# A change to a kernel

A Trainium2 kernel in raw Bass. Each change is traced through the code before it is run; then its result is given, and at the end why.

## The inputs

The reference program's inputs, by name, type and shape:

~~~text
L0_attn_a_x: float32 [2, 2048, 256]
L0_attn_a_gamma: float32 [256]
L0_attn_a_w_qkva: float32 [768, 256]
L0_attn_b_W_q: float32 [256, 1024]
L0_attn_b_W_k: float32 [256, 1024]
L0_attn_b_W_v: float32 [256, 1024]
L0_attn_b_W_o: float32 [1024, 256]
L0_ffn_W1: float32 [1024, 256]
L0_ffn_b1: float32 [1024]
L0_ffn_W2: float32 [256, 1024]
L0_ffn_b2: float32 [256]
~~~

## The kernel

This version passes the check below. Parts that the changes do not touch are left out, as marked.

~~~python
import concourse.bass as bass
from concourse import mybir
from contextlib import ExitStack
FP32 = mybir.dt.float32
FP32R = mybir.dt.float32r
ALU = mybir.AluOpType
ACT = mybir.ActivationFunctionType
START = 1
P = 128
B, T, D = 2, 2048, 256
DC = D // P
BLK = 512
CH = BLK // P
NBLK = T // BLK
TILES = T // P
FF = 1024
FC = FF // P
H, DK = 16, 64
PAIRS = H // 2
SUB = 2 * P
NSUB = T // SUB
GP = 4
UNITS = NSUB * 4
# ... lines 24 to 26 left out
def hybrid_kernel(nc, x_d, gamma_d, wqkva_d, wq_d, wk_d, wv_d, wo_d, w1_d, b1_d, w2_d, b2_d, out_d):
    x_view = x_d.rearrange("b (n p) d -> b p n d", p=P)
    out_view = out_d.rearrange("b (n p) d -> b p n d", p=P)
    wqk_view = [w.rearrange("(k p) c -> p k c", p=P) for w in (wq_d, wk_d)]
    outer = ExitStack()
    with outer:
        def sbuf(stack, name, shape, dtype=FP32):
            return stack.enter_context(nc.sbuf_tensor(name, shape, dtype))
# ... lines 35 to 48 left out
            def sem(name):
                used.append(nc.alloc_semaphore(name))
                return used[-1]
            def sems(name):
                return [sem(f"{name}{b}") for b in range(B)]
# ... lines 54 to 60 left out
        ring_hi = sbuf(outer, "ring_hi", [P, GP * 2 * DC * P], FP32R)
        ring_lo = sbuf(outer, "ring_lo", [P, GP * 2 * DC * P], FP32R)
        b1_sb = sbuf(outer, "b1_sb", [P, FC])
        b2_sb = sbuf(outer, "b2_sb", [P, D])
# ... lines 65 to 68 left out
        ln_rstd = sbuf(outer, "ln_rstd", [P, B, CH])
# ... lines 70 to 73 left out
        bank = [outer.enter_context(nc.psum_tensor(f"bank{i}", [P, BLK], FP32)) for i in range(8)]
        w1t_dram = nc.dram_tensor("w1t_scratch", (P, DC * FF), FP32, kind="Internal").ap()
        w2t_dram = nc.dram_tensor("w2t_scratch", (P, FC * D), FP32, kind="Internal").ap()
        wqk_dram = [nc.dram_tensor(f"wqk_{part}_scratch", (P, PAIRS, 2, DC * P), FP32, kind="Internal").ap()
                    for part in ("hi", "lo")]
# ... lines 79 to 83 left out
        def rows(b, i, c=0, n=1):
            return xres[:, bass.ds((i * CH + (b * TILES + c)) * D, n * D)]
# ... lines 86 to 98 left out
            def dve_statistics(self, dve, b, i, n):
                for c in range(CH):
                    nc.vector.bn_stats(ln_stats[:, b, c, :], rows(b, i, c)).then_inc(self.stats_done[b], 1)
                dve.wait_ge(self.stats_done[b], START + (n + 1) * CH)
                nc.vector.memset(ln_filler[:, :], 0.0)
                for c in range(CH):
                    nc.vector.bn_aggr(ln_moments[:, b, c, :], ln_stats[:, b, c, :]).then_inc(self.moments_done[b], 1)
            def pool_rstd(self, pool, b, n):
                pool.wait_ge(self.moments_done[b], START + (n + 1) * CH)
                nc.gpsimd.tensor_tensor(ln_vare[:, b, :], ln_moments[:, b, :, 1], ln_eps[:, :],
                                        ALU.add).then_inc(self.vare_done[b], 1)
                pool.wait_ge(self.vare_done[b], START + n + 1)
                nc.gpsimd.tensor_tensor(ln_rstd[:, b, :], ln_vare[:, b, :], minus_half[:, :],
                                        ALU.pow).then_inc(self.rstd_done[b], 1)
            def dve_normalise(self, dve, b, i, n, factor):
                dve.wait_ge(self.transposed[b], START + n * DC)
                for c in range(CH):
                    nc.vector.tensor_scalar(self.xn[:, b, c, :], rows(b, i, c), ln_moments[:, b, c, 0:1],
                                            factor[:, b, c:c + 1], ALU.subtract, ALU.mult)\
                        .then_inc(self.normalised[b], 1)
            def pe_transpose(self, pe, b, n, banks):
                pe.wait_ge(self.normalised[b], START + (n + 1) * CH)
                for k in range(DC):
                    for c in range(CH):
                        last = nc.tensor.transpose(bank[banks[k]][:, c * P:(c + 1) * P],
                                                   self.xn[:, b, c, k * P:(k + 1) * P], ident[:, :])
                    last.then_inc(self.transposed[b], 1)
            def act_high(self, act, b, n, banks, scale=None):
                for k in range(DC):
                    act.wait_ge(self.transposed[b], START + n * DC + k + 1)
                    nc.scalar.activation(self.xhi[:, b, k, :], bank[banks[k]][:, :], ACT.Identity,
                                         scale=1.0 if scale is None else scale[:, k:k + 1])\
                        .then_inc(self.high_done[b], 1)
            def dve_low(self, dve, b, n, banks, scale=None):
                for k in range(DC):
                    dve.wait_ge(self.high_done[b], START + n * DC + k + 1)
                    if scale is None:
                        nc.vector.tensor_tensor(self.xlo[:, b, k, :], bank[banks[k]][:, :],
                                                self.xhi[:, b, k, :].bitcast(FP32), ALU.subtract)\
                            .then_inc(self.low_done[b], 1)
                    else:
                        nc.vector.scalar_tensor_tensor(self.xlo[:, b, k, :], bank[banks[k]][:, :],
                                                       scale[:, k:k + 1], self.xhi[:, b, k, :].bitcast(FP32),
                                                       ALU.mult, ALU.subtract).then_inc(self.low_done[b], 1)
        w1t_again = wv_hi[:, :, :]
        w2t_again = wv_lo[:, :, :].rearrange("p a b -> p (a b)").rearrange("p (f d) -> p f d", d=D)
        ln = LayerNorm(outer, semaphores(outer)[1])
# ... lines 146 to 150 left out
        w1t = sbuf(tern, "w1t", [P, DC, FF], FP32R)
        w2t = sbuf(tern, "w2t", [P, FC, D], FP32R)
# ... lines 153 to 155 left out
        with ExitStack() as st:
# ... lines 157 to 189 left out
            XB, KV, AB, QB, YB = (0, 1), (2, 3), 4, 5, (6, 7)
            WAB, SUMB = (2, 3, 4), 6
            WT = 2 * DC * FF // BLK
# ... lines 193 to 242 left out
                def prepare(b, n):
                    ln.pool_rstd(pool, b, n)
                    nc.gpsimd.tensor_tensor(rms_std[:, b, :], ln_moments[:, b, :, 1], plus_half[:, :],
                                            ALU.pow).then_inc(std_done[b], 1)
# ... lines 247 to 321 left out
                def prepare(b, n):
                    if b:
                        pe.wait_ge(ln.low_done[0], START + (n + 1) * DC)
                    else:
                        pe.wait_ge(ln.low_done[1], START + n * DC)
                    ln.pe_transpose(pe, b, n, XB)
# ... lines 328 to 389 left out
            def _(dve):
# ... lines 391 to 470 left out
                for n in range(len(WAB)):
                    dve.wait_ge(wa_high, n + 1)
                    cols = slice(n * D, (n + 1) * D)
                    nc.vector.tensor_tensor(wa_lo[:, :, cols], bank[WAB[n]][:, :].rearrange("p (k d) -> p k d", k=DC),
                                            wa_hi[:, :, cols].bitcast(FP32), ALU.subtract).then_inc(wa_low, 1)
# ... lines 476 to 478 left out
                dve.wait_ge(ln.rstd_done[1], START + NBLK + 1)
                ln.dve_normalise(dve, 1, 0, NBLK, ln_rstd)
# ... lines 481 to 487 stand in the diff
                hid_hi = sbuf(st, f"{tag}_hid_hi", [P, B, FC, BLK], FP32R)
# ... lines 489 to 499 stand in the diff
                block = st.enter_context(nc.Block())
# ... lines 501 to 508 left out
                def to_prepare(b, i, first, last):
# ... lines 510 to 516 stand in the diff
                        return 0, i
                    return None if first else (1, i - 1)
                def split_view(ring, m):
                    return ring[:, m * BLK:(m + 1) * BLK].rearrange("p (n k c) -> p n k c", n=2, k=DC)
                def raw_view(m):
# ... lines 522 to 573 stand in the diff
                                                            split_view(ring_hi, m).bitcast(FP32),
                                                            ALU.subtract).then_inc(raw_low, 1)
                    steps(iteration, lambda: None)(pool)
                @block.tensor
                def _(pe):
                    start_counts(pe, h_ready, out_ready)
                    def up(b, i, f, first):
                        n = b * FC + f
                        if f == 0:
                            pe.wait_ge(ln.low_done[b], START + (n0 + i + 1) * DC)
                        if not first or n > 1:
                            pe.wait_ge(gelu_done, START + i * (2 * FC) + n - 1)
                        for k in range(DC):
                            w = w1t[:, k, f * P:(f + 1) * P]
                            nc.tensor.matmul(bank[HB[f % 2]][:, :], w, ln.xhi[:, b, k, :], start=(k == 0), stop=False)
                            last = nc.tensor.matmul(bank[HB[f % 2]][:, :], w, ln.xlo[:, b, k, :],
                                                    start=False, stop=(k == DC - 1))
                        last.then_inc(h_ready, 1)
                    def down(b, i, part):
                        if part == 0:
                            pe.wait_ge(hlow_done, START + i * (2 * FC) + (b + 1) * FC)
                            pe.wait_ge(x_added[b], START + i * 2)
                        c = part // 2
                        dst = bank[OB[b][c // 2]][:, (c % 2) * D:(c % 2 + 1) * D]
                        for f in range(part % 2 * (FC // 2), (part % 2 + 1) * (FC // 2)):
                            nc.tensor.matmul(dst, hid_hi[:, b, f, c * P:(c + 1) * P], w2t[:, f, :],
                                             start=(f == 0), stop=False)
                            last = nc.tensor.matmul(dst, hid_lo[:, b, f, c * P:(c + 1) * P], w2t[:, f, :],
                                                    start=False, stop=(f == FC - 1))
                        if part % 4 == 3:
                            last.then_inc(out_ready[b], 1)
                    def prepare(b, n):
                        if b:
                            pe.wait_ge(ln.low_done[0], START + (n + 1) * DC)
                        else:
                            pe.wait_ge(ln.low_done[1], START + n * DC)
                        ln.pe_transpose(pe, b, n, XB)
                    def iteration(i, first, last):
                        for b in range(B):
                            target, before = to_prepare(b, i, first, last), former(b, i, first)
                            for f in range(FC):
# ... lines 615 to 617 left out
                                if target and f == 3:
                                    prepare(target[0], target[2])
# ... lines 620 to 627 stand in the diff
                @block.scalar
                def _(act):
                    start_counts(act, gelu_done, hhigh_done)
                    def high(b, i, f):
                        act.wait_ge(gelu_done, START + i * (2 * FC) + b * FC + f + 1)
                        nc.scalar.copy(hid_hi[:, b, f, :], hidden[:, f % 4, :]).then_inc(hhigh_done, 1)
                    def iteration(i, first, last):
                        for b in range(B):
                            target = to_prepare(b, i, first, last)
                            act.wait_ge(out_ready[b], START + i * 2)
                            for f in range(FC):
                                n = b * FC + f
                                act.wait_ge(h_ready, START + i * (2 * FC) + n + 1)
                                if not first or n > 3:
                                    act.wait_ge(hlow_done, START + i * (2 * FC) + n - 3)
                                nc.scalar.activation(hidden[:, f % 4, :], bank[HB[f % 2]][:, :], ACT.Gelu,
                                                     bias=b1_sb[:, f:f + 1]).then_inc(gelu_done, 1)
                                if f:
                                    high(b, i, f - 1)
# ... lines 647 to 661 stand in the diff
                    start_counts(dve, hlow_done, x_added)
                    def add_rows(b, i, j):
                        if j == 0:
                            dve.wait_ge(b2_added[b], START + i + 1)
# ... lines 666 to 668 left out
                    def iteration(i, first, last):
                        for b in range(B):
                            target, before = to_prepare(b, i, first, last), former(b, i, first)
                            if target:
                                tb, block_of_rows, n = target
                                dve.wait_ge(ln.rstd_done[tb], START + n + 1)
                                ln.dve_normalise(dve, tb, block_of_rows, n, ln_rstd)
                            dve.wait_ge(out_ready[b], START + i * 2)
                            for f in range(FC):
# ... lines 678 to 688 stand in the diff
                                    ln.dve_low(dve, tb, n, XB)
                                if before and f == 5:
                                    add_rows(*before, 0)
# ... lines 692 to 722 stand in the diff
            a_ready, a_masked, b_ready, b_masked = sem("C_a"), sem("C_am"), sem("C_b"), sem("C_bm")
            u_ready, ut_done, os_done = sem("C_u"), sem("C_ut"), sem("C_os")
            d_ready, d_added = sem("C_d"), sem("C_da")
            o_ready, o_added, o_high, o_low = sem("C_o"), sem("C_oa"), sem("C_oh"), sem("C_ol")
            u_turned, u_saved, u_landed, urow_done = sem("C_uturned"), sem("C_usaved"), sem("C_uland"), sem("C_urow")
            k_turned, k_saved, k_landed, krow_done = sem("C_kturned"), sem("C_ksaved"), sem("C_kland"), sem("C_krow")
            out_ready, x_added = sem("C_out"), sem("C_xadd")
            SB, CB = (0, 1, 2, 3), (4, 5, 6, 7)
            QKB = (SB[0], CB[0], SB[1], CB[1], CB[2], SB[2], CB[3], SB[3])
            VB = (SB[0], CB[0], SB[1], CB[1])
# ... lines 733 to 738 stand in the diff
            def norm_after(j):
# ... lines 740 to 753 left out
            def _(sp):
# ... lines 755 to 781 left out
                for j in range(UNITS):
# ... lines 783 to 800 left out
                    if j == UNITS - 3:
                        sp.wait_ge(v_ready, 4 * 2 * NSUB)
                        sp.dma_start(wv_hi[:, :, :].rearrange("p a b -> p (a b)").bitcast(FP32), w1t_dram).then_inc(tern_loaded, 16)
# ... lines 804 to 810 stand in the diff
            def _(pool):
                nc.gpsimd.memset(state[:, :, :, :, :], 0.0).then_inc(state_zero, 1)
                nc.gpsimd.memset(causal[:, :], 1.0).then_inc(mask_zero, 1)
                pool.wait_ge(mask_zero, 1)
                nc.gpsimd.affine_select(out=causal[:, :], in_=causal[:, :], compare_op=ALU.is_ge, fill=0.0,
                                        base=0, pattern=[[1, P]], channel_multiplier=-1).then_inc(masks_done, 1)
                for j in range(UNITS + 1):
                    if j:
                        for g in range(2):
                            pool.wait_ge(o_high, 2 * (j - 1) + g + 1)
                            nc.gpsimd.tensor_tensor(ot_lo[:, g, :, :].rearrange("p m t -> p (m t)"), o_sum[:, (j - 1) % 2, g, :],
                                                    ot_hi[:, g, :, :].rearrange("p m t -> p (m t)").bitcast(FP32),
                                                    ALU.subtract).then_inc(o_low, 1)
# ... lines 824 to 829 stand in the diff
                    n, hf = s // 2, s % 2
                    pe.wait_ge(ln.low_done[1], START + (n0 + n // 2 + 1) * DC)
                    for x, part in ((0, 1), (1, 0)):
                        for pp in range(GP):
# ... lines 834 to 836 left out
                            dst = bank[QKB[GP * x + pp]][:, :].rearrange("p (b t) -> p b t", b=B)
# ... lines 838 to 845 left out
                def values(s, banks, banks_free):
# ... lines 847 to 849 left out
                    for m in range(4):
                        b, part = m // 2, m % 2
# ... lines 852 to 891 left out
                def state_change(j):
                    n, c, hf = unit_of(j)
                    pe.wait_ge(urow_done, 2 * (j + 1))
                    for g in range(2):
                        pe.wait_ge(b_masked, 4 * j + g + 1)
                        for m in range(4):
                            p, b = hf * GP + g * 2 + m // 2, m % 2
                            for h in range(2):
                                k = krow[:, j % 2, g, m, half(h)]
                                dst = bank[SB[g]]
# ... lines 902 to 909 left out
                def o_by_scores(j):
# ... lines 911 to 913 left out
                    for g in range(2):
                        for m in range(4):
                            p, b = hf * GP + g * 2 + m // 2, m % 2
                            for h in range(2):
                                last = nc.tensor.matmul(bank[SB[2 + g]][half(1 - h), m * P:(m + 1) * P],
                                                        v_all[:, c, b, p * P + h * DK:p * P + (h + 1) * DK],
                                                        sc_b[:, 2 * g + h, m, :], start=(m == 0), stop=True, skip_group_check=True)
# ... lines 921 to 938 stand in the diff
                            if x < 2 and j - 1 < LAST_STATE:
                                pe.wait_ge(d_added, 2 * (j - 1) + x + 1)
                            elif x >= 2:
                                pe.wait_ge(o_added, 2 * (j - 1) + x - 1)
# ... lines 943 to 957 left out
                    else:
                        if v_set(j) is not None:
                            values(v_set(j), VB, lambda x: free(VB[x]))
                        if norm_after(j):
                            pe.wait_ge(v_done, 4 * (v_set(j) + 1) - 2)
                            ln.pe_transpose(pe, 0, n0 + norm_after(j), XB[0])
                            pe.wait_ge(v_done, 4 * (v_set(j) + 1))
# ... lines 965 to 970 stand in the diff
                            pe.wait_ge(v_done, 4 * (v_set(j) + 1))
                        if norm_after(j):
                            for b in range(B):
                                pe.wait_ge(ln.low_done[b], START + (n0 + norm_after(j) + 1) * DC)
# ... lines 975 to 977 left out
                for j in range(UNITS + 1):
                    if j < UNITS:
# ... lines 980 to 987 left out
                        scores_of(j, lambda g, m, h: kt[half(h), hf * GP + g * 2 + m // 2, m % 2, c, :], pairs_ready, a_ready)
# ... lines 989 to 994 stand in the diff
                        scores_of(j - 1, lambda g, m, h: ut[half(h), g, m, :],
                                  lambda x: pe.wait_ge(a_masked, 4 * j + x + 1) if j < UNITS else None, b_ready)
                    if j < UNITS:
                        pe.wait_ge(krow_done, 2 * (j + 1))
                        u_by_scores(j)
# ... lines 1000 to 1007 stand in the diff
                    act.wait_ge(qk_ready, 8 * s + x + 1)
                    to = (kt, qt)[x // GP]
                    nc.scalar.copy(to[:, s % 2 * GP + x % GP, :, :, :].rearrange("p b c t -> p (b c t)"),
                                   bank[QKB[x]][:, :]).then_inc(qk_done, 1)
# ... lines 1012 to 1014 left out
                        .then_inc(v_done, 1)
# ... lines 1016 to 1021 stand in the diff
                        nc.scalar.copy(rows_tile[:, g, :, :].rearrange("p m (r d) -> p m r d", r=4),
                                       landed_tile[:, :, g, :, :].rearrange("p r m d -> p m r d")).then_inc(done, 1)
                def store_u_rows(j):
                    if j:
                        act.wait_ge(d_ready, 2 * j)
# ... lines 1027 to 1036 left out
                for j in range(UNITS + 1):
# ... lines 1038 to 1048 left out
                    if qk_set(j) is not None:
                        for x in range(8):
                            store_qk(qk_set(j), x)
                            if j and x < 2:
                                high(j - 1, x)
# ... lines 1054 to 1064 stand in the diff
                        if j < LAST_STATE:
# ... lines 1066 to 1071 stand in the diff
                    for x in range(4):
# ... lines 1073 to 1087 left out
                def turn_u(j):
                    dve.wait_ge(ut_done, 4 * (j + 1))
# ... lines 1090 to 1095 stand in the diff
                for j in range(UNITS + 1):
                    if j < UNITS:
                        mask_scores(j, sc_a, a_ready, a_masked)
                    if j:
                        n, c, hf = unit_of(j - 1)
                        mask_scores(j - 1, sc_b, b_ready, b_masked)
                        for g in range(2 if j - 1 < LAST_STATE else 0):
                            dve.wait_ge(d_ready, 2 * (j - 1) + g + 1)
                            dst = state[:, hf, g, :, :].rearrange("p m t -> p (m t)")
# ... lines 1105 to 1107 left out
                    if j:
                        for g in range(2):
                            dve.wait_ge(o_ready, 2 * (j - 1) + g + 1)
                            dve.wait_ge(os_done, 4 * (j - 1) + 2 * g + 2)
                            dst = o_sum[:, (j - 1) % 2, g, :]
# ... lines 1113 to 1121 left out
                    if norm_after(j + 1):
                        if norm_after(j + 1) == NBLK:
# ... lines 1124 to 1129 stand in the diff
                        rows_of = xres[:, :].rearrange("p (b s) -> p b s", b=B)[:, :, g * D:(g + 1) * D]
                        to = SB[1] if qk_set(j) is not None else CB[2]
                        if j > 1:
# ... lines 1133 to 1139 stand in the diff
def kernel(**inputs):
    import numpy as _np
# ... lines 1142 to 1150 left out
    for i, (shape, dtype) in enumerate(_OUTS):
# ... lines 1152 to 1157 left out
~~~

## The check

Each version is built for the chip and then run in the instruction-level simulator with its race detector on. The run must end, and the outputs must be finite and agree with the reference within bounds. A version can fail by a data race, a semaphore race, a deadlock, NaN or inf, wrong values, a read of memory that it has not written, or a refusal by the build. The simulator fills memory that was never written with NaN and refuses most reads of bytes that still belong to an earlier tile.

## Change 1, to the kernel above

~~~diff
--- before.py
+++ after.py
@@ -481,7 +481,7 @@
                 add_block(1, NBLK - 1)
                 ln.dve_low(dve, 1, NBLK, XB)
         wqa.close()
-        def feed_forward(tag, stage, w1t, w2t, final):
+        def feed_forward(tag, stage, w1t, w2t):
             with ExitStack() as st:
                 sem, sems = semaphores(st)
                 hidden = sbuf(st, f"{tag}_hidden", [P, 4, BLK])
@@ -489,11 +489,10 @@
                 hid_lo = sbuf(st, f"{tag}_hid_lo", [P, B, FC, BLK], FP32R)
                 h_ready, gelu_done, hhigh_done, hlow_done = sem(f"{tag}_h"), sem(f"{tag}_gelu"), sem(f"{tag}_hhigh"), sem(f"{tag}_hlow")
                 out_ready, x_added, b2_added = sems(f"{tag}_out"), sems(f"{tag}_xadd"), sems(f"{tag}_b2")
-                stored, w_saved = sem(f"{tag}_store"), sem(f"{tag}_wsave")
-                if not final:
-                    wqk_raw = sbuf(st, f"{tag}_wqk_raw", [P, DC, H * DK])
-                    raw_loaded, raw_high, raw_low = sem(f"{tag}_raw"), sem(f"{tag}_rawhigh"), sem(f"{tag}_rawlow")
-                    split_saved, ring_loaded = [sem(f"{tag}_split{x}") for x in range(2)], sem(f"{tag}_ring")
+                w_saved = sem(f"{tag}_wsave")
+                wqk_raw = sbuf(st, f"{tag}_wqk_raw", [P, DC, H * DK])
+                raw_loaded, raw_high, raw_low = sem(f"{tag}_raw"), sem(f"{tag}_rawhigh"), sem(f"{tag}_rawlow")
+                split_saved, ring_loaded = [sem(f"{tag}_split{x}") for x in range(2)], sem(f"{tag}_ring")
                 n0 = stage * NBLK
                 XB, HB, OB = (0, 1), (2, 3), ((4, 5), (6, 7))
                 LAG = 2
@@ -510,7 +509,7 @@
                     if b == 0:
                         return None if first else (1, i, n0 + i)
                     if last:
-                        return None if final else (0, 0, n0 + NBLK)
+                        return 0, 0, n0 + NBLK
                     return 0, i + 1, n0 + i + 1
                 def former(b, i, first):
                     if b:
@@ -522,52 +521,37 @@
                     return wqk_raw[:, :, m * 2 * P:(m + 1) * 2 * P].rearrange("p k (n c) -> p n k c", c=P)
                 @block.sync
                 def _(sp):
-                    if not final:
-                        sp.dma_start(wqk_raw[:, :, :], wqk_view[0]).then_inc(raw_loaded, 16)
-                        sp.dma_start(w1t_dram, w1t.rearrange("p a b -> p (a b)").bitcast(FP32)).then_inc(w_saved, 16)
-                        sp.dma_start(w2t_dram, w2t.rearrange("p a b -> p (a b)").bitcast(FP32)).then_inc(w_saved, 16)
-                        for x in range(2):
-                            for part, ring, done in ((0, ring_hi, raw_high), (1, ring_lo, raw_low)):
-                                sp.wait_ge(done, (x + 1) * 4)
-                                sp.dma_start(wqk_dram[part][:, :, x, :],
-                                             ring[:, :].bitcast(FP32).rearrange("p (n c) -> p n c", n=PAIRS))\
-                                    .then_inc(split_saved[x], 16)
-                            if x == 0:
-                                sp.dma_start(wqk_raw[:, :, :], wqk_view[1]).then_inc(raw_loaded, 16)
-                        for x in range(2):
-                            sp.wait_ge(split_saved[x], 32)
-                        for part, ring in ((0, ring_hi), (1, ring_lo)):
-                            sp.dma_start(ring[:, :].bitcast(FP32),
-                                         wqk_dram[part][:, 0:GP, :, :].rearrange("p n x c -> p (n x c)"))\
-                                .then_inc(ring_loaded, 16)
-                        sp.wait_ge(ring_loaded, 32)
-                        sp.wait_ge(w_saved, 32)
-                    if final:
-                        with sp.Fori(0, NBLK - 1) as i:
-                            for b in range(B):
-                                sp.wait_ge(x_added[b], START + (i + 1) * 2)
-                                sp.dma_start(out_view[b, :, bass.ds(i * CH, CH), :],
-                                             rows(b, i, 0, CH).rearrange("p (n d) -> p n d", d=D)).then_inc(stored, 16)
-                        last = NBLK - 1
-                        for b in range(B):
-                            for j in range(2):
-                                sp.wait_ge(x_added[b], START + last * 2 + j + 1)
-                                sp.dma_start(out_view[b, :, last * CH + 2 * j:last * CH + 2 * j + 2, :],
-                                             rows(b, last, 2 * j, 2).rearrange("p (n d) -> p n d", d=D)).then_inc(stored, 16)
-                        sp.wait_ge(stored, 16 * B * (NBLK - 1) + 16 * B * 2)
+                    sp.dma_start(wqk_raw[:, :, :], wqk_view[0]).then_inc(raw_loaded, 16)
+                    sp.dma_start(w1t_dram, w1t.rearrange("p a b -> p (a b)").bitcast(FP32)).then_inc(w_saved, 16)
+                    sp.dma_start(w2t_dram, w2t.rearrange("p a b -> p (a b)").bitcast(FP32)).then_inc(w_saved, 16)
+                    for x in range(2):
+                        for part, ring, done in ((0, ring_hi, raw_high), (1, ring_lo, raw_low)):
+                            sp.wait_ge(done, (x + 1) * 4)
+                            sp.dma_start(wqk_dram[part][:, :, x, :],
+                                         ring[:, :].bitcast(FP32).rearrange("p (n c) -> p n c", n=PAIRS))\
+                                .then_inc(split_saved[x], 16)
+                        if x == 0:
+                            sp.dma_start(wqk_raw[:, :, :], wqk_view[1]).then_inc(raw_loaded, 16)
+                    for x in range(2):
+                        sp.wait_ge(split_saved[x], 32)
+                    for part, ring in ((0, ring_hi), (1, ring_lo)):
+                        sp.dma_start(ring[:, :].bitcast(FP32),
+                                     wqk_dram[part][:, 0:GP, :, :].rearrange("p n x c -> p (n x c)"))\
+                            .then_inc(ring_loaded, 16)
+                    sp.wait_ge(ring_loaded, 32)
+                    sp.wait_ge(w_saved, 32)
                 @block.gpsimd
                 def _(pool):
                     start_counts(pool, b2_added)
                     def iteration(i, first, last):
                         for b in range(B):
-                            if not (last and final):
-                                ln.pool_rstd(pool, b, n0 + i + 1)
+                            ln.pool_rstd(pool, b, n0 + i + 1)
                             pool.wait_ge(ln.normalised[b], START + (n0 + i + 1) * CH)
                             nc.gpsimd.tensor_tensor(rows(b, i, 0, CH).rearrange("p (n d) -> p n d", d=D),
                                                     rows(b, i, 0, CH).rearrange("p (n d) -> p n d", d=D),
                                                     b2_sb[:, None, :].to_broadcast([P, CH, D]),
                                                     ALU.add).then_inc(b2_added[b], 1)
-                            if first and not final:
+                            if first:
                                 for m in range(4):
                                     pool.wait_ge(raw_high, b * 4 + m + 1)
                                     nc.gpsimd.tensor_tensor(split_view(ring_lo, m), raw_view(m),
@@ -620,8 +604,7 @@
                             for part in range(FC - LAG, FC if before else 0):
                                 down(*before, part)
                     def tail():
-                        if not final:
-                            prepare(1, n0 + NBLK)
+                        prepare(1, n0 + NBLK)
                         for part in range(8):
                             down(1, NBLK - 1, part)
                     steps(iteration, tail)(pe)
@@ -647,15 +630,14 @@
                                 if target and f == 4:
                                     ln.act_high(act, target[0], target[2], XB)
                             high(b, i, FC - 1)
-                            if first and not final:
+                            if first:
                                 act.wait_ge(raw_loaded, 16 * (b + 1))
                                 if b:
                                     act.wait_ge(split_saved[0], 32)
                                 for m in range(4):
                                     nc.scalar.copy(split_view(ring_hi, m), raw_view(m)).then_inc(raw_high, 1)
                     def tail():
-                        if not final:
-                            ln.act_high(act, 1, n0 + NBLK, XB)
+                        ln.act_high(act, 1, n0 + NBLK, XB)
                     steps(iteration, tail)(act)
                 @block.vector
                 def _(dve):
@@ -678,11 +660,11 @@
                                 dve.wait_ge(hhigh_done, START + i * (2 * FC) + b * FC + f + 1)
                                 nc.vector.tensor_tensor(hid_lo[:, b, f, :], hidden[:, f % 4, :],
                                                         hid_hi[:, b, f, :].bitcast(FP32), ALU.subtract).then_inc(hlow_done, 1)
-                                if f == 1 and not (last and final):
+                                if f == 1:
                                     if last:
                                         dve.wait_ge(x_added[b], START + 2)
                                     ln.dve_statistics(dve, b, 0 if last else i + 1, n0 + i + 1)
-                                if last and b and not final and f == 3:
+                                if last and b and f == 3:
                                     dve.wait_ge(ln.rstd_done[1], START + n0 + NBLK + 1)
                                     ln.dve_normalise(dve, 1, 0, n0 + NBLK, ln_rstd)
                                 if target and f == 4:
@@ -692,31 +674,48 @@
                             if before:
                                 add_rows(*before, 1)
                     def tail():
-                        if not final:
-                            ln.dve_low(dve, 1, n0 + NBLK, XB)
+                        ln.dve_low(dve, 1, n0 + NBLK, XB)
                         for j in range(2):
                             add_rows(1, NBLK - 1, j)
                     steps(iteration, tail)(dve)
-        feed_forward("B", 1, w1t[:, :, :], w2t[:, :, :], False)
+        feed_forward("B", 1, w1t[:, :, :], w2t[:, :, :])
         tern.close()
         with ExitStack() as st:
             sem, sems = semaphores(st)
-            causal = sbuf(st, "causal", [P, P])
-            qt = sbuf(st, "qt", [P, PAIRS, B, 2, P])
-            kt = sbuf(st, "kt", [P, PAIRS, B, 2, P])
-            v_all = sbuf(st, "v_all", [P, 2, B, H * DK])
-            krow = sbuf(st, "krow", [P, 2, 2, 4, P])
-            urow = sbuf(st, "urow", [P, 2, 4, P])
-            k32 = sbuf(st, "k32", [P, 4, 2, 4, 32])
-            sc_a = sbuf(st, "sc_a", [P, 4, 4, P])
+            work = -(-nc.sbuf_base // 32) * 32
+            def place(name, kb, shape, dtype=FP32):
+                return nc.alloc_sbuf_tensor_at(name, shape, dtype, offset=work + kb * 1024)
+            sc_a = place("sc_a", 0, [P, 4, 4, P])
+            ut = place("ut", 8, [P, 2, 4, P])
+            urow = place("urow", 12, [P, 2, 4, P])
+            v_all = place("v_all", 16, [P, 2, B, H * DK])
+            o_sum = place("o_sum", 32, [P, 2, 2, BLK])
+            ot_hi = place("ot_hi", 40, [P, 2, 4, P], FP32R)
+            ot_lo = place("ot_lo", 44, [P, 2, 4, P], FP32R)
+            k32 = place("k32", 48, [P, 4, 2, 4, 32])
+            state = place("state", 52, [P, 2, 2, 4, P])
+            kt = place("kt", 60, [P, PAIRS, B, 2, P])
+            qt = place("qt", 76, [P, PAIRS, B, 2, P])
+            krow = place("krow", 92, [P, 2, 2, 4, P])
+            causal = place("causal", 100, [P, P])
             sc_b = ln.xn[:, :, :, :].rearrange("p b c d -> p (b c d)").rearrange("p (k m t) -> p k m t", k=4, m=4)
-            ut = sbuf(st, "ut", [P, 2, 4, P])
             turned = sc_a[:, 0:2, :, :].rearrange("p a m t -> p (a m t)").rearrange("p (t g m d) -> p t g m d", t=4, g=2, m=4)
             landed = sc_a[:, 2:4, :, :].rearrange("p a m t -> p (a m t)").rearrange("p (r g m d) -> p r g m d", r=4, g=2, m=4)
-            o_sum = sbuf(st, "o_sum", [P, 2, 2, BLK])
-            ot_hi = sbuf(st, "ot_hi", [P, 2, 4, P], FP32R)
-            ot_lo = sbuf(st, "ot_lo", [P, 2, 4, P], FP32R)
-            state = sbuf(st, "state", [P, 2, 2, 4, P])
+            hidden_0 = place("D_hidden_0", 12, [P, 2, BLK])
+            hidden_1 = place("D_hidden_1", 92, [P, 2, BLK])
+            lo_v = place("D_lo_v", 16, [P, 4, BLK], FP32R)
+            lo_k0 = place("D_lo_k0", 60, [P, 4, BLK], FP32R)
+            hi_q = place("D_hi_q", 76, [P, FC, BLK], FP32R)
+            lo_s = place("D_lo_s", 52, [P, 4, BLK], FP32R)
+            lo_k1 = place("D_lo_k1", 68, [P, 4, BLK], FP32R)
+            def hidden(n):
+                return (hidden_0, hidden_1)[n % 4 // 2][:, n % 2, :]
+            def hid_hi(b, f):
+                return hi_q[:, f, :] if b else (ring_hi, ring_lo)[f // 4][:, f % 4 * BLK:(f % 4 + 1) * BLK]
+            def hid_lo(b, f):
+                return ((lo_v, lo_k0), (lo_s, lo_k1))[b][f // 4][:, f % 4, :]
+            h_ready, gelu_done, hhigh_done, hlow_done = sem("D_h"), sem("D_gelu"), sem("D_hhigh"), sem("D_hlow")
+            down_ready, d_xadd, b2_added, stored = sems("D_out"), sems("D_xadd"), sems("D_b2"), sem("D_store")
             mask_zero, masks_done, state_zero = sem("C_maskzero"), sem("C_masks"), sem("C_zero")
             tern_loaded, slot_loaded = sem("C_ternload"), [sem(f"C_slot{x}") for x in range(GP)]
             qk_ready, qk_done, v_ready, v_done = sem("C_qk"), sem("C_qkd"), sem("C_v"), sem("C_vd")
@@ -733,6 +732,20 @@
             XB = ((SB[0], CB[0]), (SB[1], CB[1]))
             n0 = 2 * NBLK
             LAST_STATE = UNITS - 2
+            DH, DX, DO = (CB[0], CB[1]), (CB[2], CB[3]), ((SB[0], SB[1]), (SB[2], SB[3]))
+            LAG = 2
+            nd = 3 * NBLK
+            TASKS = 2 * NBLK
+            EARLY = {UNITS - 2: (0, 1, 2), UNITS - 1: (3, 4, 5), UNITS: (6, 7, 8, 9, 10)}
+            MASKED = (6, 7)
+            def early(j):
+                return EARLY.get(j, ())
+            def early_end(j):
+                return sum(len(v) for k, v in EARLY.items() if k <= j)
+            def to_prepare(i, b):
+                if b == 0:
+                    return (1, i) if i else None
+                return (0, i + 1) if i + 1 < NBLK else None
             block = st.enter_context(nc.Block())
             def unit_of(j):
                 return j // 4, j // 2 % 2, j % 2
@@ -804,7 +817,14 @@
                         sp.dma_start(wv_lo[:, :, :].rearrange("p a b -> p (a b)").bitcast(FP32), w2t_dram).then_inc(tern_loaded, 16)
                 for x in range(GP):
                     sp.wait_ge(slot_loaded[x], 32 * (2 * NSUB - 1))
+                for i in range(NBLK):
+                    for b in range(B):
+                        for j in range(2):
+                            sp.wait_ge(d_xadd[b], 2 * i + j + 1)
+                            sp.dma_start(out_view[b, :, i * CH + 2 * j:i * CH + 2 * j + 2, :],
+                                         rows(b, i, 2 * j, 2).rearrange("p (n d) -> p n d", d=D)).then_inc(stored, 16)
                 sp.wait_ge(tern_loaded, 32)
+                sp.wait_ge(stored, 16 * 2 * B * NBLK)
                 sp.wait_ge(k_landed, 64 * UNITS)
                 sp.wait_ge(u_landed, 64 * LAST_STATE)
             @block.gpsimd
@@ -824,6 +844,15 @@
                     if norm_after(j + 1):
                         for b in range(B):
                             ln.pool_rstd(pool, b, n0 + norm_after(j + 1))
+                for i in range(NBLK):
+                    for b in range(B):
+                        if i + 1 < NBLK:
+                            ln.pool_rstd(pool, b, nd + i + 1)
+                        pool.wait_ge(ln.normalised[b], START + (nd + i + 1) * CH)
+                        nc.gpsimd.tensor_tensor(rows(b, i, 0, CH).rearrange("p (n d) -> p n d", d=D),
+                                                rows(b, i, 0, CH).rearrange("p (n d) -> p n d", d=D),
+                                                b2_sb[:, None, :].to_broadcast([P, CH, D]),
+                                                ALU.add).then_inc(b2_added[b], 1)
             @block.tensor
             def _(pe):
                 def project(s, banks_free, after_keys=None):
@@ -921,18 +950,54 @@
                         last.then_inc(o_ready, 1)
                 def out_product(j, to):
                     n, c, hf = unit_of(j)
-                    for b in range(B):
-                        for g in range(2):
-                            pe.wait_ge(o_low, 2 * j + g + 1)
+                    for g in range(2):
+                        pe.wait_ge(o_low, 2 * j + g + 1)
+                        for b in range(B):
                             for e in range(2):
                                 p, m = hf * GP + g * 2 + e, 2 * e + b
                                 dst = bank[to][:, b * D:(b + 1) * D]
                                 w = [x[:, p * D:(p + 1) * D] for x in (wo_hi, wo_lo)]
-                                first, done = g == 0 and e == 0, g == 1 and e == 1
-                                nc.tensor.matmul(dst, ot_hi[:, g, m, :], w[0], start=first, stop=False)
-                                nc.tensor.matmul(dst, ot_hi[:, g, m, :], w[1], start=False, stop=False)
-                                last = nc.tensor.matmul(dst, ot_lo[:, g, m, :], w[0], start=False, stop=done)
+                                first, done = g + e + b == 0, g == 1 and e == 1
+                                nc.tensor.matmul(dst, ot_hi[:, g, m, :], w[0], start=first, stop=False, skip_group_check=True)
+                                nc.tensor.matmul(dst, ot_hi[:, g, m, :], w[1], start=False, stop=False, skip_group_check=True)
+                                last = nc.tensor.matmul(dst, ot_lo[:, g, m, :], w[0], start=False, stop=done,
+                                                        skip_group_check=True)
                     last.then_inc(out_ready, 1)
+                def up(n):
+                    b, f = n // FC % 2, n % FC
+                    if n == 0:
+                        pe.wait_ge(tern_loaded, 32)
+                    if f == 0:
+                        pe.wait_ge(ln.low_done[b], START + (nd + n // FC // 2 + 1) * DC)
+                    if n > 1:
+                        pe.wait_ge(gelu_done, n - 1)
+                    for k in range(DC):
+                        w = w1t_again[:, k, f * P:(f + 1) * P]
+                        nc.tensor.matmul(bank[DH[n % 2]][:, :], w, ln.xhi[:, b, k, :], start=(k == 0), stop=False)
+                        last = nc.tensor.matmul(bank[DH[n % 2]][:, :], w, ln.xlo[:, b, k, :], start=False, stop=(k == DC - 1))
+                    last.then_inc(h_ready, 1)
+                def down(t, part):
+                    i, b = t // 2, t % 2
+                    if part == 0:
+                        pe.wait_ge(hlow_done, (t + 1) * FC)
+                        if i:
+                            pe.wait_ge(d_xadd[b], 2 * i)
+                        elif b:
+                            pe.wait_ge(o_added, 2 * UNITS)
+                    c = part // 2
+                    dst = bank[DO[b][c // 2]][:, (c % 2) * D:(c % 2 + 1) * D]
+                    for f in range(part % 2 * (FC // 2), (part % 2 + 1) * (FC // 2)):
+                        nc.tensor.matmul(dst, hid_hi(b, f)[:, c * P:(c + 1) * P], w2t_again[:, f, :], start=(f == 0), stop=False)
+                        last = nc.tensor.matmul(dst, hid_lo(b, f)[:, c * P:(c + 1) * P], w2t_again[:, f, :],
+                                                start=False, stop=(f == FC - 1))
+                    if part % 4 == 3:
+                        last.then_inc(down_ready[b], 1)
+                def prepare(b, n):
+                    if b:
+                        pe.wait_ge(ln.low_done[0], START + (n + 1) * DC)
+                    else:
+                        pe.wait_ge(ln.low_done[1], START + n * DC)
+                    ln.pe_transpose(pe, b, n, DX)
                 def between(j):
                     if j >= 1:
                         def s_free(x):
@@ -965,6 +1030,9 @@
                             ln.pe_transpose(pe, 1, n0 + norm_after(j), XB[1])
                         for x in (*SB[2:], *CB):
                             free(x)
+                        for m in early(j):
+                            if j < UNITS or m not in MASKED:
+                                up(m)
                         if j:
                             out_product(j - 1, CB[2])
                         if v_set(j) is not None:
@@ -989,6 +1057,8 @@
                         if j > 1:
                             pe.wait_ge(d_added, 2 * (j - 1))
                             pe.wait_ge(x_added, j - 1)
+                        if early(j - 1):
+                            pe.wait_ge(gelu_done, early_end(j - 1))
                         by_state(j)
                     if j:
                         pe.wait_ge(ut_done, 4 * j)
@@ -1000,8 +1070,28 @@
                     if j:
                         if j - 1 < LAST_STATE:
                             state_change(j - 1)
+                        if j == UNITS:
+                            for m in MASKED:
+                                up(m)
                         o_by_scores(j - 1)
                     between(j)
+                pe.wait_ge(x_added, UNITS)
+                for t in range(1, TASKS):
+                    i, b = t // 2, t % 2
+                    target = to_prepare(i, b)
+                    started = early_end(UNITS) - FC if t == 1 else 0
+                    parts = 0
+                    for f in range(started, FC):
+                        up(t * FC + f)
+                        if f >= LAG:
+                            down(t - 1, parts)
+                            parts += 1
+                        if target and f == 3:
+                            prepare(target[0], nd + target[1])
+                    for part in range(parts, FC):
+                        down(t - 1, part)
+                for part in range(FC):
+                    down(TASKS - 1, part)
             @block.scalar
             def _(act):
                 def store_qk(s, x):
@@ -1016,6 +1106,21 @@
                 def high(j, g):
                     act.wait_ge(o_added, 2 * j + g + 1)
                     nc.scalar.copy(ot_hi[:, g, :, :].rearrange("p m t -> p (m t)"), o_sum[:, j % 2, g, :]).then_inc(o_high, 1)
+                def gelu(n):
+                    t, f = n // FC, n % FC
+                    act.wait_ge(h_ready, n + 1)
+                    if n == 0:
+                        act.wait_ge(d_ready, 2 * LAST_STATE)
+                    if f == 0 and t > 1:
+                        act.wait_ge(down_ready[t % 2], t // 2 * 2)
+                    if n > 3:
+                        act.wait_ge(hlow_done, n - 3)
+                    nc.scalar.activation(hidden(n), bank[DH[n % 2]][:, :], ACT.Gelu, bias=b1_sb[:, f:f + 1]).then_inc(gelu_done, 1)
+                def hidden_high(n):
+                    act.wait_ge(gelu_done, n + 1)
+                    if n == FC:
+                        act.wait_ge(b_ready, 4 * UNITS)
+                    nc.scalar.copy(hid_hi(n // FC % 2, n % FC), hidden(n)).then_inc(hhigh_done, 1)
                 def store_rows(landed_tile, rows_tile, landing, count, done):
                     act.wait_ge(landing, 64 * (count + 1))
                     for g in range(2):
@@ -1054,11 +1159,23 @@
                             if x == 5 and j < LAST_STATE:
                                 store_u_rows(j)
                     else:
+                        if j == UNITS:
+                            for m in MASKED:
+                                gelu(m)
+                                hidden_high(m)
+                        rest = [m for m in early(j) if j < UNITS or m not in MASKED]
                         for m in range(4):
                             if v_set(j) is not None:
                                 store_v(v_set(j), VB, m)
                             if m < 2:
                                 high(j - 1, m)
+                                if rest:
+                                    gelu(rest[m])
+                        if rest:
+                            hidden_high(rest[0])
+                            gelu(rest[2])
+                            hidden_high(rest[1])
+                            hidden_high(rest[2])
                         if norm_after(j):
                             for b in range(B):
                                 ln.act_high(act, b, n0 + norm_after(j), XB[b])
@@ -1066,6 +1183,16 @@
                             store_u_rows(j)
                     if j + 1 < UNITS:
                         store_k_rows(j + 1)
+                for t in range(1, TASKS):
+                    target = to_prepare(t // 2, t % 2)
+                    started = early_end(UNITS) - FC if t == 1 else 0
+                    for f in range(started, FC):
+                        gelu(t * FC + f)
+                        if f > started:
+                            hidden_high(t * FC + f - 1)
+                        if target and f == 4:
+                            ln.act_high(act, target[0], nd + target[1], DX)
+                    hidden_high(t * FC + FC - 1)
             @block.vector
             def _(dve):
                 def mask_scores(j, to, ready, masked):
@@ -1090,6 +1217,22 @@
                     for g in range(2):
                         nc.vector.transpose(turned[:, :, g, :, :], ut[:, g, :, :].rearrange("p m (t i) -> p t m i", i=32))\
                             .then_inc(u_turned, 1)
+                def low(n):
+                    dve.wait_ge(hhigh_done, n + 1)
+                    if n % FC == 0 and n // FC > 1:
+                        dve.wait_ge(down_ready[n // FC % 2], n // FC // 2 * 2)
+                    nc.vector.tensor_tensor(hid_lo(n // FC % 2, n % FC), hidden(n), hid_hi(n // FC % 2, n % FC).bitcast(FP32),
+                                            ALU.subtract).then_inc(hlow_done, 1)
+                def add_down(t, j):
+                    i, b = t // 2, t % 2
+                    if j == 0:
+                        dve.wait_ge(b2_added[b], i + 1)
+                    dve.wait_ge(down_ready[b], 2 * i + j + 1)
+                    nc.vector.tensor_tensor(rows(b, i, 2 * j, 2), bank[DO[b][j]][:, :], rows(b, i, 2 * j, 2),
+                                            ALU.add).then_inc(d_xadd[b], 1)
+                def normalise_for(b, i):
+                    dve.wait_ge(ln.rstd_done[b], START + nd + i + 1)
+                    ln.dve_normalise(dve, b, i, nd + i, ln_rstd)
                 dve.wait_ge(masks_done, 1)
                 dve.wait_ge(state_zero, 1)
                 turn_keys(0)
@@ -1124,6 +1267,12 @@
                             dve.wait_ge(x_added, 8)
                         for b in range(B):
                             ln.dve_statistics(dve, b, norm_after(j + 1) % NBLK, n0 + norm_after(j + 1))
+                    for m in early(j):
+                        low(m)
+                        if m == FC - 1:
+                            normalise_for(0, 1)
+                        if m in (5, FC + 1):
+                            ln.dve_statistics(dve, m // FC, 1, nd + 1)
                     if j:
                         dve.wait_ge(out_ready, j)
                         g = n * 2 + c
@@ -1133,7 +1282,6 @@
                             dve.wait_ge(x_added, j - 1)
                         nc.vector.tensor_tensor(rows_of, bank[to][:, :].rearrange("p (b d) -> p b d", b=B), rows_of,
                                                 ALU.add).then_inc(x_added, 1)
-        feed_forward("D", 3, w1t_again, w2t_again, True)
 _INS = ["L0_attn_a_x", "L0_attn_a_gamma", "L0_attn_a_w_qkva", "L0_attn_b_W_q", "L0_attn_b_W_k", "L0_attn_b_W_v",
         "L0_attn_b_W_o", "L0_ffn_W1", "L0_ffn_b1", "L0_ffn_W2", "L0_ffn_b2"]
 _OUTS = [((B, T, D), "float32")]
~~~

### Trace

1. The hunks in order.
 - `feed_forward` loses `final`; semaphore `stored` and the final-only branches go.
 - In stage B, SP, Pool, PE, ACT and DVE keep their former `not final` paths.
 - The attention block gets `place(...)`, fixed offsets 0 to 100 KiB above `work`. Aliases are added: `hidden_0/1`, `lo_v`, `lo_k0`, `hi_q`, `lo_s`, `lo_k1`, plus D_ semaphores.
 - Constants are added: `DH`=(4,5), `DX`=(6,7), `DO`=((0,1),(2,3)), `EARLY`, `MASKED`.
 - SP stores output on `d_xadd`. Pool gets a block loop with `b2_added`.
 - PE: `out_product` is reordered; `up`, `down`, `prepare`, early ups and a task loop are added.
 - ACT: `gelu`, `hidden_high`, early calls and a task loop are added.
 - DVE: `low`, `add_down`, `normalise_for` and early calls inside the unit loop are added. `feed_forward("D", ...)` is removed.

2. Stage B. Formerly `final` was False there, so `not (last and final)` was True and `return None if final else (0, 0, n0 + NBLK)` gave the tuple. Each kept line is the one that already ran, and `stored` served only the final branch. This closes.

3. Placement. Sizes per partition: `sc_a` 8 KiB (0-8), `ut` 4 (8-12), `urow` 4 (12-16), `v_all` 16 (16-32), `o_sum` 8 (32-40), `ot_hi`/`ot_lo` 4 each (40-48), `k32` 4 (48-52), `state` 8 (52-60), `kt` 16 (60-76), `qt` 16 (76-92), `krow` 8 (92-100), `causal` 0.5. None overlaps another. The list is the old set of tensors, so growth is only the rounding to 32.

4. `out_product`. Could dropping b=1's start leave stale sums? `first = g + e + b == 0` starts only at columns 0-255. The Trainium skill's PSUM page says a start clears the written bits of the whole bank in the written quadrants, so b=1's first matmul finds clear bits at 256-511 and overwrites. Later matmuls add. Twelve products land on each half as before.

5. Early aliases, with UNITS=32 and LAST_STATE=30. At j=30, `gelu(0)` writes `hidden_0` over `urow`. It waits `d_ready` 60, which `state_change(29)` completes. `gelu(2)` writes `hidden_1` at 92-96, slot 0 of `krow`, last used for unit 30. It needs h_ready 3 from `up(2)`, which PE issues after `u_by_scores(30)`, and the skill's TensorE page says matmuls complete in program order. `low(0)` writes `lo_v` at 16-24, slot c=0 of `v_all`. Units 28 and 29 use c=0, and `o_by_scores(29)` precedes `up(0)` on PE.

6. Later aliases. `low(4)` at j=31 writes over `kt` hf=0, whose last printed PE use is the scores of unit 30. `hidden_high(8)` writes `hi_q` over `qt` after `b_ready` 128, which the unit-31 scores reach. `low(8)` writes `lo_s` over `state`; `by_state(31)` ran on PE before `up(8)`.

7. `normalise_for(0, 1)` at j=32 writes `ln.xn[:, 0]`, which is `sc_b[0:2]`. Could it precede `o_by_scores(31)`, since `up(7)` is issued before that? DVE has already passed `dve.wait_ge(o_ready, 2 * (j - 1) + g + 1)`, that is 63 and 64, in the same trip, before the early loop. Those increments come from `o_by_scores(31)` itself, so the reads are over.

8. Early waits, j=30: `up(2)` needs gelu_done 1; ACT runs `high(29,0)`, `gelu(0)`, `high(29,1)`, `gelu(1)`, `hidden_high(0)`, `gelu(2)`. `high` needs `o_added`, which DVE issues before `low(0)`. At j=32 `gelu(7)` needs hlow_done 4, reached at j=31, and `gelu(10)` needs 7, reached by `low(6)`. Banks 4 and 5: `by_state(31)` waits gelu_done 3, equal to `early_end(30)`. No cycle appears in the printed order. The qk_set and norm_after bodies are left out; nothing here rests on guessing them.

9. Counts after the unit loop. DVE has run `low` for m=0..2, 3..5 and 6..10, so hlow_done ends this phase at 11. Statistics for n=13 are done for both batches (m=5 and m=9). `normalise_for(0, 1)` was called once. The last DVE instruction at j=32 is the row add incrementing `x_added` to 32, which PE awaits before its tasks.

10. PE task t=1: `started` = 11-8 = 3. `up(11)` waits gelu_done 10, and ACT supplies 11 in the early part. `down(0, 0)` waits hlow_done 8, met, and the parts of `down(0, part)` write banks 0 and 1, whose DVE readers precede x_added 32. `prepare(0, 13)` finds normalised[0] satisfied by step 9.

11. ACT task t=1: `gelu(11)` waits hlow_done 8, `gelu(12)` 9, `gelu(13)` 10, `gelu(14)` 11: all met. `gelu(15)` waits `hlow_done, n - 3` = 12. Who makes the twelfth increment?

12. Only `low(n)` increments `hlow_done`, and its only call is `for m in early(j): low(m)`, covering 0..10. After the final hunk's `ALU.add).then_inc(x_added, 1)` the next line is `_INS`; the removed `feed_forward("D", ...)` stood between. PE, ACT, Pool and SP each gained a task loop; DVE gained none. Could one be in the left-out lines? Those are unchanged and cannot call the newly defined `low` or `add_down`. The 1124 and 1133 hunks, with the lines between them printed, run to the end of the DVE function.

13. Consequences. `add_down` has no call, so `d_xadd` stays at 0 and SP sticks at `sp.wait_ge(d_xadd[b], 2 * i + j + 1)` with value 1. ACT sticks at `gelu(15)` with hlow_done 11. No `ln.dve_low` is issued for n=13, so low_done[0] never reaches the value `up(16)` needs; and `down(1, 0)` would need hlow_done 16. Pool passes b=0 of its first block, then b=1 and i=1, until `normalised[0]` for n=14 never arrives.

14. Weighing. The aliases and the `out_product` reorder hold on the printed lines, and no earlier race or refusal was found. The missing DVE task work stops the run on every schedule: ACT and SP wait on values that no remaining instruction can raise. The forecast is a hang after the unit loop, before any output store.

Verdict before the run: it deadlocks (chance of passing: 2 in 100).

### Result

The version deadlocked.

~~~text
DeadlockException: Deadlock detected!
simulate(): machine quiescent with 20 timeline(s) still parked — deadlock:
  core 0 I-10753: parked on SemWait { wait: SyncWait { sync_type: semaphore, id: 114, ant_name: Some("ln_low_done0"), wait_mode: sem_ge_imm, wait_value: Some(29), wait_reg: None }, receive_overhead_ns: 12 }
  core 0 I-12792: parked on SemWait { wait: SyncWait { sync_type: semaphore, id: 188, ant_name: Some("D_hlow"), wait_mode: sem_ge_imm, wait_value: Some(12), wait_reg: None }, receive_overhead_ns: 8 }
  core 0 I-14484: parked on SemWait { wait: SyncWait { sync_type: semaphore, id: 97, ant_name: Some("barrier_Pool_Activation_PE_DVE_SP_release"), wait_mode: sem_ge_imm, wait_value: Some(1), wait_reg: None }, receive_overhead_ns: 11 }
  core 0 I-3792: parked on SemWait { wait: SyncWait { sync_type: semaphore, id: 191, ant_name: Some("D_xadd0"), wait_mode: sem_ge_imm, wait_value: Some(1), wait_reg: None }, receive_overhead_ns: 0 }
  core 0 I-4006: parked on SemWait { wait: SyncWait { sync_type: semaphore, id: 102, ant_name: Some("ln_moments_done0"), wait_mode: sem_ge_imm, wait_value: Some(61), wait_reg: None }, receive_overhead_ns: 35 }
[cut]
~~~

## Trying a fix

Steps 11 to 13 found it. `D_hlow` at 12 is ACT's `gelu(15)`; `ln_low_done0` at 29 is PE's `up(16)`; `D_xadd0` at 1 is SP's first store; `ln_moments_done0` at 61 is Pool's `pool_rstd(0, 14)`. The message is cut. DVE needs its task loop.

~~~diff
--- before.py
+++ after.py
@@ -1283,4 +1283,22 @@
                         nc.vector.tensor_tensor(rows_of, bank[to][:, :].rearrange("p (b d) -> p b d", b=B), rows_of,
                                                 ALU.add).then_inc(x_added, 1)
+                dve.wait_ge(x_added, UNITS)
+                for t in range(1, TASKS):
+                    i, b = t // 2, t % 2
+                    target = to_prepare(i, b)
+                    started = early_end(UNITS) - FC if t == 1 else 0
+                    if target and t > 1:
+                        normalise_for(*target)
+                    for f in range(started, FC):
+                        low(t * FC + f)
+                        if f == 1 and i + 1 < NBLK:
+                            ln.dve_statistics(dve, b, i + 1, nd + i + 1)
+                        if target and f == 4:
+                            ln.dve_low(dve, target[0], nd + target[1], DX)
+                        if f == 5:
+                            add_down(t - 1, 0)
+                    add_down(t - 1, 1)
+                for j in range(2):
+                    add_down(TASKS - 1, j)
 _INS = ["L0_attn_a_x", "L0_attn_a_gamma", "L0_attn_a_w_qkva", "L0_attn_b_W_q", "L0_attn_b_W_k", "L0_attn_b_W_v",
         "L0_attn_b_W_o", "L0_ffn_W1", "L0_ffn_b1", "L0_ffn_W2", "L0_ffn_b2"]
~~~

The loop raises `hlow_done` from 11 to 64, supplies `low_done` and the moments for later blocks, and runs `add_down` for all eight tasks, so each `d_xadd` ends at 8. Task 1 starts at f=3, which skips the statistics already taken early, and its normalise is guarded by `t > 1`. The wait for `x_added` 32 orders the last row adds before block 3's statistics. The remaining risk is an alias or semaphore race first reached in the tasks. Chance of passing: 85 in 100.

The patched version passed the check.

The run confirms that the missing DVE loop was the whole fault that the check sees; it is not a run on a chip. The patch cures it and gives up no overlap or part of the change. The added `dve.wait_ge(x_added, UNITS)` is redundant: `low(11)` waits for a high part that follows `up(11)`, which PE issues after the same wait. No run tested that line alone.

## Why change 1 failed

The deciding rule comes from the code: a wait whose value no remaining instruction can raise never passes. Before the change, `feed_forward("D", 3, w1t_again, w2t_again, True)` built the programs of all five engines together, so DVE's share came with the rest.

A chip would hang too (not run); the Trainium skill's page on debugging hangs lists unsatisfiable semaphore waits as a cause.

The trace in hindsight. Steps 11 and 12 decided it, and the message bears them out.

Step 13 is false in "until `normalised[0]` for n=14 never arrives". At i=1, b=0 Pool stops earlier, in `pool_rstd(0, 14)`, on `moments_done[0]`. The `normalised[0]` wait after it needs 57, the block-13 value, which `normalise_for(0, 1)` already gives.

Step 8 is false in "nothing here rests on guessing them": at j=30 ACT's early calls stand in the `else` of `if qk_set(j) is not None:`, and the body of `qk_set` is left out. The run reaches `gelu(15)`, which settles that no earlier cycle exists in the unit loop. The aliases of steps 5 to 7 drew no complaint before the stop; the patched version keeps them and passes.

To carry over. When a change dissolves a shared multi-engine stage into per-engine task loops, check that every engine received its loop, and for each wait in the new loops count the calls, not the definitions, that raise its semaphore.
